# A change to a kernel

A Trainium2 kernel in Tile. Each change is traced through the code before it is run; then its result is given, and at the end why.

## The inputs

The reference program's inputs, by name, type and shape:

~~~text
L0_attn_hidden_states: float32 [8, 256, 256]
L0_attn_Wq: float32 [2048, 256]
L0_attn_Wk: float32 [2048, 256]
L0_attn_Wv: float32 [2048, 256]
L0_attn_Wg: float32 [2048, 256]
L0_attn_Wo: float32 [256, 2048]
L0_attn_Ws1: float32 [16, 256]
L0_attn_Ws2: float32 [1024, 16]
L0_attn_bs2: float32 [1024]
L0_attn_g_norm_weight: float32 [128]
L0_ffn_gate_W_packed: int32 [2048, 128]
L0_ffn_gate_scales: float32 [2048, 8]
L0_ffn_up_W_packed: int32 [2048, 128]
L0_ffn_up_scales: float32 [2048, 8]
L0_ffn_down_W_packed: int32 [256, 1024]
L0_ffn_down_scales: float32 [256, 64]
~~~

## The kernel

This version passes the check below. Lines that stand in the diff are not repeated here, as marked.

~~~python
from contextlib import ExitStack
import numpy as np
import concourse.bass as bass
import concourse.tile as tile
from concourse import mybir
from concourse._compat import with_exitstack
from concourse.masks import make_identity, make_upper_triangular
F32 = mybir.dt.float32
I32 = mybir.dt.int32
AF = mybir.ActivationFunctionType
ALU = mybir.AluOpType
AX = mybir.AxisListType
PSUM = bass.MemoryType.PSUM
P = 128
B, T, D = 8, 256, 256
H, DK, M = 16, 128, 64
MLP = 2048
NQ = MLP // 32 // 8
NTOK = B * T
G = 512
NG = NTOK // G
TC = G // P
EPS = 1e-5
CLAMP = 32.0
# ... lines 25 to 30 stand in the diff
    const = ctx.enter_context(tc.tile_pool(name="const", bufs=1))
# ... lines 32 to 42 stand in the diff
    mask = const.tile([P, 3 * P], F32, tag="mask", name="mask")
    tri, ones = mask[:, 0:P], mask[:, P : 2 * P]
    nhalf = const.tile([P, TC], F32, tag="nhalf", name="nhalf")
    bm2 = const.tile([P, 1], F32, tag="bm2", name="bm2")
    bm6 = const.tile([P, 1], F32, tag="bm6", name="bm6")
    cos = const.tile([P, T], F32, tag="cos", name="cos")
    sin = const.tile([P, T], F32, tag="sin", name="sin")
    w_s1 = const.tile([P, 2, 64], F32, tag="w_s1", name="w_s1")
    w_s2 = const.tile([64, H * M], F32, tag="w_s2", name="w_s2")
    one_at = const.tile([64, 1], F32, tag="one_at", name="one_at")
    gw = const.tile([P, 1], F32, tag="gw", name="gw")
    w_o = const.tile([P, H, D], F32, tag="w_o", name="w_o")
    w_gate = const.tile([P, 2, MLP], F32, tag="w_gate", name="w_gate")
    w_up = const.tile([P, 2, MLP], F32, tag="w_up", name="w_up")
# ... lines 57 to 62 stand in the diff
            out=res[:, g * TC : (g + 1) * TC, :],
# ... lines 64 to 72 stand in the diff
    for r in (0, 32):
# ... lines 74 to 83 stand in the diff
    make_upper_triangular(nc, mask[:, 2 * P : 3 * P])
    nc.gpsimd.memset(nhalf, -0.5)
# ... lines 86 to 91 stand in the diff
        rstd = ln.tile([P, TC], F32, tag="rstd", name="rstd")
        for i in range(TC):
            nc.vector.bn_stats(st[:, i, :], res[:, g * TC + i, :])
# ... lines 95 to 100 stand in the diff
                nc.vector.tensor_scalar(
                    xn[:, i, :], res[:, g * TC + h + i, :], mv[:, h + i, 0:1],
                    rstd[:, h + i : h + i + 1], ALU.subtract, ALU.mult,
                )
            yield
            ps = bank()
            for c in range(2):
                for i in range(2):
                    nc.tensor.transpose(
                        ps[:, (2 * c + i) * P : (2 * c + i + 1) * P], xn[:, i, c::2], ident
# ... lines 111 to 195 stand in the diff
                    ffn_down(g, q, i)
# ... lines 197 to 202 stand in the diff
        for h in range(0, H, 4):
            nc.sync.dma_start(out=w_o[:, h : h + 4, :], in_=a["wo"][:, h : h + 4, :])
            nc.gpsimd.tensor_scalar(
                w_o[:, h : h + 4, :], w_o[:, h : h + 4, :], gw, 0.5, ALU.mult, ALU.mult
            )
    def low_rank(g):
        rT = p1.tile([64, G], F32, tag="rT", name="rT")
        ps = bank()
        for c in range(2):
            nc.tensor.matmul(
                ps[0:64, :], lhsT=w_s1[:, c, :], rhs=xT[:, c, g * G : (g + 1) * G],
                start=c == 0, stop=c == 1,
# ... lines 215 to 241 stand in the diff
            nc.tensor.matmul(ps[:, ts], lhsT=rT[0:17, ts], rhs=w_s2[0:17, ms], start=True, stop=True)
# ... lines 243 to 311 stand in the diff
                )
                nc.tensor.matmul(
                    ok[:, 2 * b + 1, mj], lhsT=at[:, P : 2 * P], rhs=es[:, 2 * b, mj],
                    start=True, stop=False,
                )
                nc.tensor.matmul(
# ... lines 318 to 486 stand in the diff
        np.arange(0, DK, 2, dtype=np.float32) / np.float32(DK)
    )
    ang = (pos[None, :] * inv[:, None].astype(np.float32)).astype(np.float32)
    c, s = np.cos(ang).astype(np.float32), np.sin(ang).astype(np.float32)
    return np.concatenate([c, c]), np.concatenate([-s, s])
def _layout(x):
    c = np.ascontiguousarray
    half = MLP // 2
    def pairs(ws):
        w = np.stack([w.T.reshape(P, 2, H // 2, 2 * DK) for w in ws])
        return c(w.transpose(3, 1, 0, 2, 4))
    def packed_in(w):
        return c(w.reshape(half, 2, -1).transpose(2, 1, 0).reshape(-1, MLP))
    cos, sin = _tables()
    n = {k: np.asarray(v) for k, v in x.items()}
    at, ff = "L0_attn_", "L0_ffn_"
    return {
        "x": c(n[at + "hidden_states"].reshape(NTOK, D)),
        "wqkvg": pairs([n[at + w] for w in ("Wq", "Wk", "Wv", "Wg")]),
        "wo": c(n[at + "Wo"].T.reshape(H, DK, D).transpose(1, 0, 2)),
        "ws1": c(np.pad(n[at + "Ws1"].T.reshape(P, 2, 1, 16), [(0, 0)] * 3 + [(0, 16)]).repeat(2, 2).reshape(P, 128)),
        "one_at": (np.arange(64) % 32 == 16).astype(np.float32).reshape(64, 1),
        "ws2": c(n[at + "Ws2"].T),
        "bs2": c(n[at + "bs2"].reshape(1, H * M)),
        "gw": c(n[at + "g_norm_weight"].reshape(DK, 1)),
        "gate": packed_in(n[ff + "gate_W_packed"]),
        "gate_s": packed_in(n[ff + "gate_scales"]),
        "up": packed_in(n[ff + "up_W_packed"]),
        "up_s": packed_in(n[ff + "up_scales"]),
        "down": c(n[ff + "down_W_packed"].T.reshape(8, P, D).transpose(1, 0, 2).reshape(P, MLP)),
        "down_s": c(n[ff + "down_scales"].T.reshape(8, NQ, D).transpose(1, 0, 2).reshape(NQ, MLP)),
        "cos": c(cos),
        "sin": c(sin),
    }
def kernel(**inputs):
    import concourse.bacc as bacc
    from concourse.bass_utils import run_bass_kernel_spmd
    nc = bacc.Bacc("TRN2", target_bir_lowering=False, num_devices=1)
    arrays, aps = {}, {}
    for name, v in _layout(inputs).items():
        key = f"in_{name}_dram"
        arrays[key] = v
        aps[name] = nc.dram_tensor(key, v.shape, mybir.dt.from_np(v.dtype), kind="ExternalInput").ap()
    out = nc.dram_tensor("out_0_dram", (NTOK, D), F32, kind="ExternalOutput").ap()
    with tile.TileContext(nc) as tc:
        layer_kernel(tc, aps, out)
    r = run_bass_kernel_spmd(nc, [arrays], core_ids=[0])
    return r.results[0]["out_0_dram"].reshape(B, T, D)
~~~

## The check

Each version is built for the chip and then run in the instruction-level simulator with its race detector on. The run must end, and the outputs must be finite and agree with the reference within bounds. A version can fail by a data race, a semaphore race, a deadlock, NaN or inf, wrong values, a read of memory that it has not written, or a refusal by the build. The simulator fills memory that was never written with NaN and refuses most reads of bytes that still belong to an earlier tile. Tile gives a tile its slot at its first write; tiles of one tag take their slots in the order in which the code first writes them, while other ready work may be reordered; a deadlock over slots is found when the kernel is built. The race detector takes semaphore waits and drains, with what follows from them, as order. Queue order serves between TensorE's matmuls and transposes, except in the row-tile case below; on another engine it does not order a compute instruction's write after an earlier compute instruction's read, whatever the distance. It also counts as data races, when nothing orders them, two engines on one PSUM bank and 32-partition quadrant, reads included; two matmuls from different row tiles of one tiling mode into one bank and quadrant; and two Pool instructions in which different Q7 cores both read or both write the same 16 partitions, the cores being counted from each operand's start partition. A wait on an engine's compute instruction covers its earlier compute instructions. Most reads of SBUF or PSUM bytes last written under another tensor's name are refused, padding included.

## Change 1, to the kernel above

~~~diff
--- before.py
+++ after.py
@@ -25,6 +25,23 @@
 SCALE = DK ** -0.5
 GELU_C = 0.7978845608028654
 GELU_A = 0.044715
+POS = {
+    "scores": (0.0, 0.04),
+    "turn": 0.07,
+    "softmax": 0.15,
+    "weights": (0.19, 0.22),
+    "low": 0.2,
+    "states": 0.3,
+    "outputs": (0.3, 0.36),
+    "back": (0.55, 0.6),
+    "close": (0.1, 0.25),
+    "rope": (0.4, 0.5, 0.6, 0.7),
+    "sums": 0.55,
+    "vg": (0.12, 0.33, 0.45, 0.65),
+}
+NORMS = {1: 1, 3: 2, 5: 3}
+LAST = [1.8, 2.0]
+DUE = [3, 6, 6, 7, 8, 9, 10, 11, 12, 12, 13, 14, 15, 16, 17, 18, 18, 19, 20, 21, 22, 23, 24]
 @with_exitstack
 def layer_kernel(ctx: ExitStack, tc: tile.TileContext, a: dict, out: bass.AP):
     nc = tc.nc
@@ -32,11 +49,35 @@
     ps_p = ctx.enter_context(tc.tile_pool(name="ps", bufs=8, space=PSUM))
     ln = ctx.enter_context(tc.tile_pool(name="ln", bufs=1))
     ff = ctx.enter_context(tc.tile_pool(name="ff", bufs=2))
-    aw = ctx.enter_context(tc.tile_pool(name="aw", bufs=2))
+    de = ctx.enter_context(tc.tile_pool(name="de", bufs=1))
+    aw = ctx.enter_context(tc.tile_pool(name="aw", bufs=1))
     p1 = ctx.enter_context(tc.tile_pool(name="p1", bufs=1))
     p2 = ctx.enter_context(tc.tile_pool(name="p2", bufs=2))
+    chains = []
+    held = {}
+    def need(*gens):
+        while any(c in chains for c in gens):
+            tick()
+    def tick():
+        for c in list(chains):
+            if next(c, chains) is chains:
+                chains.remove(c)
+    def new(pool, shape, tag, bufs=1, dtype=F32):
+        users = held.setdefault(tag, [])
+        if len(users) >= bufs:
+            need(*users[-bufs])
+        t = pool.tile(shape, dtype, tag=tag, name=tag, bufs=bufs)
+        users.append([])
+        at_tag[id(t)] = t, users[-1]
+        return t
+    at_tag = {}
+    def chain(gen, *tiles):
+        chains.append(gen)
+        for t in tiles:
+            at_tag[id(t)][1].append(gen)
+        return gen
     def bank():
-        return ps_p.tile([P, 512], F32, tag="ps", name="ps")
+        return new(ps_p, [P, 512], "ps", 8)
     res = const.tile([P, NTOK // P, D], F32, tag="res", name="res")
     xT = const.tile([P, 2, NTOK], F32, tag="xT", name="xT")
     ident = const.tile([P, P], F32, tag="ident", name="ident")
@@ -57,6 +98,7 @@
     w_down = const.tile([P, 2, MLP], F32, tag="w_down", name="w_down")
     w_dn = w_down.rearrange("p n (c d) -> p (n c) d", d=D)
     steps = [(g, hp) for g in range(NG) for hp in range(H // 2)]
+    N = len(steps)
     wts = {}
     def load_x(g):
         nc.sync.dma_start(
@@ -64,9 +106,10 @@
             in_=a["x"][g * G : (g + 1) * G, :].rearrange("(i p) d -> p i d", p=P),
         )
     def load_w(n, k):
-        w = aw.tile([P, 2, 2, 2 * DK], F32, tag=f"wts{k}", name=f"wts{k}")
-        nc.sync.dma_start(out=w, in_=a["wqkvg"][steps[n][1]][:, k : k + 2])
-        wts[n, k] = w
+        if n < N:
+            w = aw.tile([P, 2, 2, 2 * DK], F32, tag=f"wts{k}", name=f"wts{k}")
+            nc.sync.dma_start(out=w, in_=a["wqkvg"][steps[n][1]][:, k : k + 2])
+            wts[n, k] = w
     load_x(0)
     nc.sync.dma_start(out=w_s1.rearrange("p c f -> p (c f)"), in_=a["ws1"])
     nc.sync.dma_start(out=one_at, in_=a["one_at"])
@@ -74,10 +117,9 @@
         nc.sync.dma_start(out=w_s2[r : r + 16, :], in_=a["ws2"])
         nc.sync.dma_start(out=w_s2[r + 16 : r + 17, :], in_=a["bs2"])
     load_w(0, 0)
-    load_w(0, 2)
     nc.sync.dma_start(out=cos, in_=a["cos"])
     nc.sync.dma_start(out=sin, in_=a["sin"])
-    load_w(1, 0)
+    load_w(0, 2)
     make_identity(nc, ident)
     nc.gpsimd.memset(ones, 1.0)
     make_upper_triangular(nc, mask[:, 0:P])
@@ -86,6 +128,7 @@
     nc.gpsimd.memset(bm2, -2.0)
     nc.gpsimd.memset(bm6, -6.0)
     ctx.enter_context(tc.manual_schedule())
+    normed = {}
     def norm(g):
         st = ln.tile([P, TC, 6], F32, tag="st", name="st")
         mv = ln.tile([P, TC, 2], F32, tag="mv", name="mv")
@@ -95,6 +138,7 @@
             nc.vector.bn_aggr(mv[:, i, :], st[:, i, :])
         nc.vector.tensor_scalar(rstd, mv[:, :, 1], EPS, None, ALU.add)
         nc.gpsimd.tensor_tensor(rstd, rstd, nhalf, ALU.pow)
+        yield
         for h in (0, 2):
             xn = ln.tile([P, 2, D], F32, tag="xn", name="xn")
             for i in range(2):
@@ -111,85 +155,131 @@
                     )
             t = g * G + h * P
             nc.scalar.copy(xT[:, :, t : t + 2 * P], ps.rearrange("p (c t) -> p c t", c=2))
+            yield
     LD, CH = 512, 256
-    def decode():
-        for name, w in (("gate", w_gate), ("up", w_up), ("down", w_down)):
-            for l in range(0, MLP, LD):
-                pks = ff.tile([P, LD], I32, tag="f", name="pk", bufs=8)
-                scs = ff.tile([P, LD], F32, tag="f", name="sc", bufs=8)
-                nc.sync.dma_start(out=pks, in_=a[name][:, l : l + LD])
-                for r in range(8):
-                    nc.sync.dma_start(
-                        out=scs[16 * r : 16 * r + 16, :],
-                        in_=a[name + "_s"][r : r + 1, l : l + LD].to_broadcast([16, LD]),
-                    )
-                for o in range(0, LD, CH):
-                    part(pks[:, o : o + CH], scs[:, o : o + CH], w[:, :, l + o : l + o + CH])
-                    yield
-    def part(pk, sc, w):
-        u = ff.tile([P, 2, CH], I32, tag="f", name="u", bufs=8)
-        sg = ff.tile([P, 2, CH], I32, tag="f", name="sg", bufs=8)
-        nc.vector.tensor_scalar(u[:, 0, :], pk, 7, None, ALU.bitwise_and)
-        nc.vector.tensor_scalar(u[:, 1, :], pk, 4, 7, ALU.logical_shift_right, ALU.bitwise_and)
-        nc.vector.tensor_scalar(sg[:, 0, :], pk, 8, 28, ALU.bitwise_and, ALU.logical_shift_left)
-        nc.vector.tensor_scalar(sg[:, 1, :], pk, 128, 24, ALU.bitwise_and, ALU.logical_shift_left)
-        ra = ff.tile([P, 2, CH], F32, tag="f", name="ra", bufs=8)
-        rb = ff.tile([P, 2, CH], F32, tag="f", name="rb", bufs=8)
-        nc.scalar.activation(ra, u, AF.Relu, bias=bm2, scale=0.5)
-        nc.scalar.activation(rb, u, AF.Relu, bias=bm6)
-        nc.gpsimd.tensor_tensor(ra, ra, rb, ALU.add)
-        nc.vector.scalar_tensor_tensor(rb, u, 0.5, ra, ALU.mult, ALU.add)
-        nc.gpsimd.tensor_tensor(rb, rb, sc.unsqueeze(1).to_broadcast([P, 2, CH]), ALU.mult)
-        nc.vector.tensor_tensor(w.bitcast(I32), rb.bitcast(I32), sg, ALU.bitwise_xor)
+    packed = {}
+    parts = []
+    def load_packed(m):
+        if m < 12:
+            q, name = m // 3, ("gate", "up", "down")[m % 3]
+            pk = new(de, [P, LD], "pk", 2, I32)
+            sc = new(de, [P, LD], "sc", 2)
+            def of_quarter(ap):
+                if name == "down":
+                    return ap[:, q * LD : (q + 1) * LD]
+                return ap.rearrange("p (o f) -> p o f", o=2)[:, :, q * CH : (q + 1) * CH]
+            shape = (lambda t: t) if name == "down" else (
+                lambda t: t.rearrange("p (o f) -> p o f", o=2)
+            )
+            nc.sync.dma_start(out=shape(pk), in_=of_quarter(a[name]))
+            for r in range(8):
+                s8 = of_quarter(a[name + "_s"])[r : r + 1]
+                nc.sync.dma_start(
+                    out=shape(sc[16 * r : 16 * r + 16, :]),
+                    in_=s8.to_broadcast([16] + list(s8.shape[1:])),
+                )
+            packed[m] = pk, sc
+    def decode_next():
+        m, o = len(parts) // 2, len(parts) % 2 * CH
+        if o == 0:
+            load_packed(m + 1)
+        q, w = m // 3, (w_gate, w_up, w_down)[m % 3]
+        pks, scs = packed[m]
+        pk, sc = pks[:, o : o + CH], scs[:, o : o + CH]
+        f = q * LD + o if m % 3 == 2 else o // CH * (MLP // 2) + q * CH
+        w = w[:, :, f : f + CH]
+        u, sg = (new(de, [P, 2, CH], k, 1, I32) for k in ("u", "sg"))
+        ra, rb = (new(de, [P, 2, CH], k, 1) for k in ("ra", "rb"))
+        def work():
+            nc.vector.tensor_scalar(u[:, 0, :], pk, 7, None, ALU.bitwise_and)
+            nc.vector.tensor_scalar(u[:, 1, :], pk, 4, 7, ALU.logical_shift_right, ALU.bitwise_and)
+            yield
+            nc.scalar.activation(ra, u, AF.Relu, bias=bm2, scale=0.5)
+            nc.scalar.activation(rb, u, AF.Relu, bias=bm6)
+            yield
+            nc.vector.tensor_scalar(sg[:, 0, :], pk, 8, 28, ALU.bitwise_and, ALU.logical_shift_left)
+            nc.vector.tensor_scalar(sg[:, 1, :], pk, 128, 24, ALU.bitwise_and, ALU.logical_shift_left)
+            nc.gpsimd.tensor_tensor(ra, ra, rb, ALU.add)
+            yield
+            nc.vector.scalar_tensor_tensor(rb, u, 0.5, ra, ALU.mult, ALU.add)
+            yield
+            nc.gpsimd.tensor_tensor(rb, rb, sc.unsqueeze(1).to_broadcast([P, 2, CH]), ALU.mult)
+            yield
+            yield
+            nc.vector.tensor_tensor(w.bitcast(I32), rb.bitcast(I32), sg, ALU.bitwise_xor)
+        parts.append(chain(work(), pks, scs, u, sg, ra, rb))
     inter = {}
-    left = [MLP // P // 4 + H // 2 // 2] * NG
-    def added(g, i):
-        done[g, i] = done.get((g, i), 0) + 1
-        if done[g, i] == left[g]:
-            t = g * TC + i
+    done = {}
+    left = 4 + H // 2 // 2
+    def added(t):
+        done[t] = done.get(t, 0) + 1
+        if done[t] == left:
             nc.sync.dma_start(
                 out=out[t * P : (t + 2) * P, :].rearrange("(i p) d -> p i d", p=P),
                 in_=res[:, t : t + 2, :],
             )
-    done = {}
+    def add_to(t, ps):
+        r = res[:, t : t + 2, :]
+        nc.vector.tensor_tensor(r, ps, r, ALU.add)
+        added(t)
+        yield
+    def blocks(q):
+        return (2 * q, 2 * q + 1, 2 * q + 8, 2 * q + 9)
     def ffn_block(g, n):
         gs = slice(g * G, (g + 1) * G)
         ns = slice(n * P, (n + 1) * P)
-        pg = bank()
+        if g == 0 and n < 8 and n % 2 == 0:
+            while len(parts) < 6 * (n // 2 + 1):
+                decode_next()
+                tick()
+            need(*parts)
+        pg = pgt = bank()
         for c in range(2):
             nc.tensor.matmul(
                 pg, lhsT=w_gate[:, c, ns], rhs=xT[:, c, gs], start=c == 0, stop=c == 1
             )
-        t = ff.tile([P, G], F32, tag="f", name="t", bufs=8)
-        nc.scalar.activation(t, pg, AF.Square)
-        nc.gpsimd.tensor_scalar(t, t, GELU_A, 1.0, ALU.mult, ALU.add)
-        nc.vector.tensor_tensor(t, pg, t, ALU.mult)
+        t = new(ff, [P, G], "t", 2)
+        def gated():
+            nc.scalar.activation(t, pg, AF.Square)
+            yield
+            nc.gpsimd.tensor_scalar(t, t, GELU_A, 1.0, ALU.mult, ALU.add)
+            yield
+            nc.vector.tensor_tensor(t, pg, t, ALU.mult)
+            yield
+            nc.scalar.activation(t, t, AF.Tanh, scale=GELU_C)
+            yield
+            nc.vector.scalar_tensor_tensor(t, t, 1.0, pg, ALU.add, ALU.mult)
+        first = chain(gated(), pgt, t)
         yield
         pu = bank()
         for c in range(2):
             nc.tensor.matmul(
                 pu, lhsT=w_up[:, c, ns], rhs=xT[:, c, gs], start=c == 0, stop=c == 1
             )
-        nc.scalar.activation(t, t, AF.Tanh, scale=GELU_C)
-        nc.vector.scalar_tensor_tensor(t, t, 1.0, pg, ALU.add, ALU.mult)
-        it = ff.tile([P, G], F32, tag="f", name="inter", bufs=8)
-        nc.vector.scalar_tensor_tensor(it, t, 0.5, pu, ALU.mult, ALU.mult)
-        inter[g, n] = it
+        it = new(ff, [P, G], "inter", 5)
+        def both():
+            while first in chains:
+                yield
+            nc.vector.scalar_tensor_tensor(it, t, 0.5, pu, ALU.mult, ALU.mult)
+            yield
+        inter[g, n] = it, chain(both(), t, it, pu)
     def ffn_down(g, q, i):
-        ps = bank().rearrange("p (i d) -> p i d", i=2)
+        need(*(inter[g, n][1] for n in blocks(q)))
+        pst = bank()
+        ps = pst.rearrange("p (i d) -> p i d", i=2)
         for k in range(2):
-            for n in range(4 * q, 4 * q + 4):
+            for n in blocks(q):
                 nc.tensor.matmul(
-                    ps[:, k, :], lhsT=inter[g, n][:, (i + k) * P : (i + k + 1) * P],
-                    rhs=w_dn[:, n, :], start=n % 4 == 0, stop=n % 4 == 3,
-                )
-        r = res[:, g * TC + i : g * TC + i + 2, :]
-        nc.vector.tensor_tensor(r, ps, r, ALU.add)
-        added(g, i)
+                    ps[:, k, :], lhsT=inter[g, n][0][:, (i + k) * P : (i + k + 1) * P],
+                    rhs=w_dn[:, n, :], start=n == 2 * q, stop=n == 2 * q + 9,
+                )
+        chain(add_to(g * TC + i, ps), pst)
     def ffn():
-        for g in range(NG):
-            for q in range(4):
-                for n in range(4 * q, 4 * q + 4):
+        for q in range(4):
+            for g in range(NG):
+                for _ in normed.pop(g, ()):
+                    pass
+                for n in blocks(q):
                     yield from ffn_block(g, n)
                     yield
                 for i in (0, 2):
@@ -197,6 +287,7 @@
                     yield
     cos_b = cos.unsqueeze(1).to_broadcast([P, 2, T])
     sin_b = sin.unsqueeze(1).to_broadcast([P, 2, T])
+    of = {n: {} for n in range(N)}
     rTs = {}
     def load_wo():
         nc.sync.dma_start(out=gw, in_=a["gw"])
@@ -215,27 +306,12 @@
             )
         nc.scalar.activation(rT, ps[0:64, :], AF.Identity, bias=one_at)
         rTs[g] = rT
-    def rope(w, gs, tag):
-        ps = bank()
-        for c in range(2):
-            nc.tensor.matmul(ps, lhsT=w[:, c, :], rhs=xT[:, c, gs], start=c == 0, stop=c == 1)
-        y = p2.tile([P, 2, T], F32, tag=tag, name=tag)
-        z = p2.tile([P, 2, T], F32, tag="z", name="z")
-        pv = ps.rearrange("p (b t) -> p b t", b=2)
-        nc.scalar.copy(z[0:64], pv[64:128])
-        nc.scalar.copy(z[64:128], pv[0:64])
-        nc.vector.tensor_tensor(y, pv, cos_b, ALU.mult)
-        nc.gpsimd.tensor_tensor(z, z, sin_b, ALU.mult)
-        nc.gpsimd.tensor_tensor(y, y, z, ALU.add)
-        return y
-    def project_qk(n):
+    def states(n):
         g, hp = steps[n]
-        gs = slice(g * G, (g + 1) * G)
         ms = slice(hp * P, (hp + 1) * P)
-        w, rT, to = wts[n, 0], rTs[g], of[n]
-        es = to["es"] = p2.tile([P, TC, P], F32, tag="es", name="es")
-        esT = to["esT"] = p2.tile([P, G], F32, tag="esT", name="esT", bufs=3)
-        enz = to["enz"] = p2.tile([P, TC, P], F32, tag="enz", name="enz")
+        rT, to = rTs[g], of[n]
+        es = to["es"] = new(p1, [P, TC, P], "es")
+        esT = to["esT"] = new(p2, [P, G], "esT", 2)
         ps, psT = bank(), bank()
         for i in range(TC):
             ts = slice(i * P, (i + 1) * P)
@@ -243,69 +319,108 @@
             nc.tensor.matmul(
                 psT[:, ts], lhsT=w_s2[32:49, ms], rhs=rT[32:49, ts], start=True, stop=True
             )
-        for t, q in ((es.rearrange("p i m -> p (i m)"), ps), (esT, psT)):
-            nc.vector.tensor_scalar(t, q, CLAMP, -CLAMP, ALU.min, ALU.max)
-            nc.scalar.activation(t, t, AF.Exp)
+        def work():
+            both = ((es.rearrange("p i m -> p (i m)"), ps), (esT, psT))
+            for t, q in both:
+                nc.vector.tensor_scalar(t, q, CLAMP, -CLAMP, ALU.min, ALU.max)
+            yield
+            for t, q in both:
+                nc.scalar.activation(t, t, AF.Exp)
+        to["states"] = chain(work(), ps, psT, es, esT)
+    def sums(n):
+        to = of[n]
+        need(to["states"])
+        es = to["es"]
+        enz = to["enz"] = new(p1, [P, TC, P], "enz")
+        pst = bank()
+        ps = pst.rearrange("p (i m) -> p i m", m=P)
+        nc.tensor.matmul(ps[:, 0::2, :], lhsT=tri, rhs=es[:, 0::2, :], start=True, stop=True)
+        nc.tensor.matmul(ps[:, 1::2, :], lhsT=ones, rhs=es[:, 0::2, :], start=True, stop=False)
+        nc.tensor.matmul(ps[:, 1::2, :], lhsT=tri, rhs=es[:, 1::2, :], start=False, stop=True)
+        def work():
+            for i in range(TC):
+                nc.vector.reciprocal(enz[:, i, :], ps[:, i, :])
+                yield
+        to["sums"] = chain(work(), pst, enz)
+    def rope(n, j, which):
+        g, hp = steps[n]
+        w = wts[n, 0][:, which, :, j * DK : (j + 1) * DK]
+        ps = bank()
+        for c in range(2):
+            nc.tensor.matmul(
+                ps, lhsT=w[:, c, :], rhs=xT[:, c, g * G : (g + 1) * G], start=c == 0, stop=c == 1
+            )
+        tag = "qk"[which]
+        y = new(p2, [P, 2, T], tag, 2)
+        z = new(p2, [P, 2, T], "z", 2)
+        pv = ps.rearrange("p (b t) -> p b t", b=2)
+        def work():
+            nc.scalar.copy(z[0:64], pv[64:128])
+            nc.scalar.copy(z[64:128], pv[0:64])
+            nc.vector.tensor_tensor(y, pv, cos_b, ALU.mult)
+            yield
+            nc.gpsimd.tensor_tensor(z, z, sin_b, ALU.mult)
+            nc.gpsimd.tensor_tensor(y, y, z, ALU.add)
+        of[n][tag, j] = y, chain(work(), ps, y, z)
+    def value(n, i):
+        to = of[n]
+        if i == 0:
+            to["v"] = new(p2, [P, TC, 2 * DK], "v", 2)
+        v, (pst, ps) = to["v"], vg(n, 0, i)
+        def work():
+            nc.scalar.copy(v[:, i : i + 2, :], ps)
+            yield
+        to["v", i] = chain(work(), pst, v)
+    def gate(n, i):
+        to = of[n]
+        if i == 0:
+            to["sg"] = new(p2, [P, TC, 2 * DK], "sgate", 2)
+        s, (pst, ps) = to["sg"][:, i : i + 2, :], vg(n, 1, i)
+        def work():
+            nc.scalar.activation(s, ps, AF.Tanh, scale=0.5)
+            yield
+            nc.vector.scalar_tensor_tensor(s, s, 1.0, ps, ALU.add, ALU.mult)
+        to["sg", i] = chain(work(), pst, to["sg"])
+    def vg(n, which, i):
+        g, w = steps[n][0], wts[n, 2]
+        pst = bank()
+        ps = pst.rearrange("p (i d) -> p i d", i=2)
+        for k in range(2):
+            tt = slice(g * G + (i + k) * P, g * G + (i + k + 1) * P)
+            for c in range(2):
+                nc.tensor.matmul(
+                    ps[:, k, :], lhsT=xT[:, c, tt], rhs=w[:, which, c, :],
+                    start=c == 0, stop=c == 1,
+                )
+        return pst, ps
+    def masked(ts, pss):
+        for t, ps in zip(ts, pss):
+            nc.vector.tensor_tensor(t, ps[:, 0 : 3 * P], mask, ALU.mult)
         yield
-        to["q"], to["k"] = [], []
-        for j in range(2):
-            js = slice(j * DK, (j + 1) * DK)
-            to["q"].append(rope(w[:, 0, :, js], gs, "q"))
-            yield
-            to["k"].append(rope(w[:, 1, :, js], gs, "k"))
-            yield
-            if j == 0:
-                ps = bank().rearrange("p (i m) -> p i m", m=P)
-                nc.tensor.matmul(ps[:, 0::2, :], lhsT=tri, rhs=es[:, 0::2, :], start=True, stop=True)
-                nc.tensor.matmul(ps[:, 1::2, :], lhsT=ones, rhs=es[:, 0::2, :], start=True, stop=False)
-                nc.tensor.matmul(ps[:, 1::2, :], lhsT=tri, rhs=es[:, 1::2, :], start=False, stop=True)
-                for i in range(TC):
-                    nc.vector.reciprocal(enz[:, i, :], ps[:, i, :])
-                yield
-    def project_vg(n):
-        g, hp = steps[n]
-        w, to = wts[n, 2], of[n]
-        v = to["v"] = p2.tile([P, TC, 2 * DK], F32, tag="v", name="v")
-        sg = to["sg"] = p2.tile([P, TC, 2 * DK], F32, tag="sgate", name="sgate")
-        for which in (0, 1):
-            for i in range(0, TC, 2):
-                ps = bank().rearrange("p (i d) -> p i d", i=2)
-                for k in range(2):
-                    tt = slice(g * G + (i + k) * P, g * G + (i + k + 1) * P)
-                    for c in range(2):
-                        nc.tensor.matmul(
-                            ps[:, k, :], lhsT=xT[:, c, tt], rhs=w[:, which, c, :],
-                            start=c == 0, stop=c == 1,
-                        )
-                if which == 0:
-                    nc.scalar.copy(v[:, i : i + 2, :], ps)
-                else:
-                    s = sg[:, i : i + 2, :]
-                    nc.scalar.activation(s, ps, AF.Tanh, scale=0.5)
-                    nc.vector.scalar_tensor_tensor(s, s, 1.0, ps, ALU.add, ALU.mult)
-                yield
-    def scores(n):
-        q, k = of[n]["q"], of[n]["k"]
-        ats = of[n]["at"] = {}
+    def scores(n, j):
+        (q, qc), (k, kc) = of[n]["q", j], of[n]["k", j]
+        need(qc, kc)
+        pss, ats = [], []
+        for b in range(2):
+            ps = bank()
+            nc.tensor.matmul(
+                ps[:, 0:T], lhsT=k[:, b, 0:P], rhs=q[:, b, :], start=True, stop=True
+            )
+            nc.tensor.matmul(
+                ps[:, T : T + P], lhsT=k[:, b, P:T], rhs=q[:, b, P:T], start=True, stop=True
+            )
+            pss.append(ps)
+            ats.append(new(p2, [P, 3 * P], "at", 5))
+        of[n]["at", j] = ats, chain(masked(ats, pss), *ats, *pss)
+    def softmax(n):
+        to = of[n]
+        need(to["at", 0][1], to["at", 1][1], to["sums"])
+        es, enz = to["es"], to["enz"]
+        okt = bank()
+        ok = okt.rearrange("p (i m) -> p i m", m=P)
         for j in range(2):
             for b in range(2):
-                ps = bank()
-                nc.tensor.matmul(
-                    ps[:, 0:T], lhsT=k[j][:, b, 0:P], rhs=q[j][:, b, :], start=True, stop=True
-                )
-                nc.tensor.matmul(
-                    ps[:, T : T + P], lhsT=k[j][:, b, P:T], rhs=q[j][:, b, P:T],
-                    start=True, stop=True,
-                )
-                at = p2.tile([P, 3 * P], F32, tag="at", name="at", bufs=5)
-                nc.vector.tensor_tensor(at, ps[:, 0 : 3 * P], mask, ALU.mult)
-                ats[j, b] = at
-    def softmax(n):
-        ats, es, enz = of[n]["at"], of[n]["es"], of[n]["enz"]
-        ok = bank().rearrange("p (i m) -> p i m", m=P)
-        for j in range(2):
-            for b in range(2):
-                at, mj = ats[j, b], slice(j * M, (j + 1) * M)
+                at, mj = to["at", j][0][b], slice(j * M, (j + 1) * M)
                 nc.tensor.matmul(
                     ok[:, 2 * b, mj], lhsT=at[:, 0:P], rhs=es[:, 2 * b, mj],
                     start=True, stop=True,
@@ -318,169 +433,194 @@
                     ok[:, 2 * b + 1, mj], lhsT=at[:, 2 * P : 3 * P], rhs=es[:, 2 * b + 1, mj],
                     start=False, stop=True,
                 )
-        pr = of[n]["pr"] = p1.tile([P, TC * 2, M], F32, tag="pr", name="pr")
+        pr = to["pr"] = new(p1, [P, TC * 2, M], "pr")
         prf = pr.rearrange("p k m -> p (k m)")
         enzf = enz.rearrange("p i m -> p (i m)")
-        mx = p2.tile([P, TC * 2], F32, tag="mx", name="mx")
-        sm = p2.tile([P, TC * 2], F32, tag="smx", name="smx")
-        nc.vector.tensor_tensor(prf, ok.rearrange("p i m -> p (i m)"), enzf, ALU.mult)
-        nc.vector.tensor_reduce(mx, pr, AX.X, ALU.max)
-        nc.gpsimd.tensor_tensor(
-            pr, pr, mx.unsqueeze(2).to_broadcast([P, TC * 2, M]), ALU.subtract
-        )
-        nc.scalar.activation(prf, prf, AF.Exp, scale=SCALE)
-        nc.vector.tensor_reduce(sm, pr, AX.X, ALU.add)
-        nc.vector.reciprocal(sm, sm)
-        nc.gpsimd.tensor_tensor(prf, prf, enzf, ALU.mult)
-        nc.vector.tensor_tensor(
-            pr, pr, sm.unsqueeze(2).to_broadcast([P, TC * 2, M]), ALU.mult
-        )
+        mx = new(p2, [P, TC * 2], "mx", 2)
+        sm = new(p2, [P, TC * 2], "smx", 2)
+        eps = to["eps"] = new(p2, [P, TC * 2], "eps", 2)
+        def work():
+            nc.vector.tensor_tensor(prf, ok.rearrange("p i m -> p (i m)"), enzf, ALU.mult)
+            nc.vector.tensor_reduce(mx, pr, AX.X, ALU.max)
+            yield
+            nc.gpsimd.tensor_tensor(
+                pr, pr, mx.unsqueeze(2).to_broadcast([P, TC * 2, M]), ALU.subtract
+            )
+            yield
+            nc.scalar.activation(prf, prf, AF.Exp, scale=SCALE)
+            yield
+            nc.vector.tensor_reduce(sm, pr, AX.X, ALU.add)
+            nc.vector.scalar_tensor_tensor(eps, sm, EPS, sm, ALU.mult, ALU.mult)
+            yield
+            nc.gpsimd.tensor_tensor(prf, prf, enzf, ALU.mult)
+        to["softmax"] = chain(work(), okt, enz, pr, mx, sm, eps)
     def turn(n):
-        prf = of[n]["pr"].rearrange("p k m -> p (k m)")
+        to = of[n]
+        need(to["softmax"])
+        prf = to["pr"].rearrange("p k m -> p (k m)")
         ps = bank()
         for i in range(TC):
             nc.tensor.transpose(ps[:, i * P : (i + 1) * P], prf[:, i * P : (i + 1) * P], ident)
-        prT = of[n]["prT"] = p1.tile([P, G], F32, tag="prT", name="prT")
-        nc.scalar.copy(prT, ps)
-    def weights(n):
-        prT, esT = of[n]["prT"], of[n]["esT"]
-        wt = of[n]["wt"] = {}
+        prT = to["prT"] = new(p1, [P, G], "prT")
+        def work():
+            nc.scalar.copy(prT, ps)
+            yield
+        to["turn"] = chain(work(), ps, prT, to["pr"])
+    def weights(n, b):
+        to = of[n]
+        need(to["turn"])
+        prT, esT = to["prT"], to["esT"]
+        pss, wt = [bank(), bank()], []
+        t0 = b * T
+        for j in range(2):
+            wt.append(new(p2, [P, 3 * P], "at", 5))
+        for j in range(2):
+            mj = slice(j * M, (j + 1) * M)
+            nc.tensor.matmul(
+                pss[j][:, 0:T], lhsT=esT[mj, t0 : t0 + P], rhs=prT[mj, t0 : t0 + T],
+                start=True, stop=True,
+            )
+            nc.tensor.matmul(
+                pss[j][:, T : T + P], lhsT=esT[mj, t0 + P : t0 + T], rhs=prT[mj, t0 + P : t0 + T],
+                start=True, stop=True,
+            )
+        to["wt", b] = wt, chain(masked(wt, pss), *wt, *pss)
+    def outputs(n, j):
+        to = of[n]
+        need(to["wt", 0][1], to["wt", 1][1], *(to[k, i] for k in ("v", "sg") for i in (0, 2)))
+        v, sg, eps = to["v"], to["sg"], to["eps"]
+        pot = bank()
+        po = pot.rearrange("p (i d) -> p i d", d=DK)
         for b in range(2):
-            for j in range(2):
-                mj, t0 = slice(j * M, (j + 1) * M), b * T
-                ps = bank()
-                nc.tensor.matmul(
-                    ps[:, 0:T], lhsT=esT[mj, t0 : t0 + P], rhs=prT[mj, t0 : t0 + T],
-                    start=True, stop=True,
-                )
-                nc.tensor.matmul(
-                    ps[:, T : T + P], lhsT=esT[mj, t0 + P : t0 + T], rhs=prT[mj, t0 + P : t0 + T],
-                    start=True, stop=True,
-                )
-                wt[j, b] = p2.tile([P, 3 * P], F32, tag="at", name="wt", bufs=5)
-                nc.vector.tensor_tensor(wt[j, b], ps[:, 0 : 3 * P], mask, ALU.mult)
-    def outputs(n):
-        wt, v, sg = of[n]["wt"], of[n]["v"], of[n]["sg"]
-        ogs = of[n]["og"] = []
-        for j in range(2):
-            po = bank().rearrange("p (i d) -> p i d", d=DK)
-            for b in range(2):
-                w = wt[j, b]
-                v0 = v[:, 2 * b, j * DK : (j + 1) * DK]
-                v1 = v[:, 2 * b + 1, j * DK : (j + 1) * DK]
-                nc.tensor.matmul(po[:, 2 * b, :], lhsT=w[:, 0:P], rhs=v0, start=True, stop=True)
-                nc.tensor.matmul(
-                    po[:, 2 * b + 1, :], lhsT=w[:, P : 2 * P], rhs=v0, start=True, stop=False
-                )
-                nc.tensor.matmul(
-                    po[:, 2 * b + 1, :], lhsT=w[:, 2 * P : 3 * P], rhs=v1, start=False, stop=True
-                )
-            ss = p2.tile([P, TC], F32, tag="ss", name="ss")
-            og = p2.tile([P, TC, DK], F32, tag="og", name="og")
+            w = to["wt", b][0][j]
+            v0 = v[:, 2 * b, j * DK : (j + 1) * DK]
+            v1 = v[:, 2 * b + 1, j * DK : (j + 1) * DK]
+            nc.tensor.matmul(po[:, 2 * b, :], lhsT=w[:, 0:P], rhs=v0, start=True, stop=True)
+            nc.tensor.matmul(
+                po[:, 2 * b + 1, :], lhsT=w[:, P : 2 * P], rhs=v0, start=True, stop=False
+            )
+            nc.tensor.matmul(
+                po[:, 2 * b + 1, :], lhsT=w[:, 2 * P : 3 * P], rhs=v1, start=False, stop=True
+            )
+        ss = new(p2, [P, TC], "ss", 2)
+        og = new(p2, [P, TC, DK], "og", 2)
+        def work():
             for i in range(TC):
                 nc.scalar.activation(
                     og[:, i, :], po[:, i, :], AF.Square, accum_out=ss[:, i : i + 1]
                 )
-            nc.vector.tensor_scalar(ss, ss, 1.0 / DK, EPS, ALU.mult, ALU.add)
+            yield
+            nc.vector.scalar_tensor_tensor(ss, ss, 1.0 / DK, eps[:, j::2], ALU.mult, ALU.add)
             nc.gpsimd.tensor_tensor(ss, ss, nhalf, ALU.pow)
+            yield
+            yield
             for i in range(TC):
                 nc.vector.scalar_tensor_tensor(
                     og[:, i, :], po[:, i, :], ss[:, i : i + 1],
                     sg[:, i, j * DK : (j + 1) * DK], ALU.mult, ALU.mult,
                 )
-            ogs.append(og)
-    def turn_back(n):
-        ogT = of[n]["ogT"] = []
-        for j in range(2):
-            ps = bank()
-            for i in range(TC):
-                nc.tensor.transpose(ps[:, i * P : (i + 1) * P], of[n]["og"][j][:, i, :], ident)
-            to = p2.tile([P, G], F32, tag="ogT", name="ogT", bufs=4)
-            nc.scalar.copy(to, ps)
-            ogT.append(to)
-    def close(n):
+        to["og", j] = og, chain(work(), pot, ss, og, eps, sg)
+    def turn_back(n, j):
+        og, c = of[n]["og", j]
+        need(c)
+        ps = bank()
+        for i in range(TC):
+            nc.tensor.transpose(ps[:, i * P : (i + 1) * P], og[:, i, :], ident)
+        ogT = new(p2, [P, G], "ogT", 4)
+        def work():
+            nc.scalar.copy(ogT, ps)
+            yield
+        of[n]["ogT", j] = ogT, chain(work(), ps, ogT)
+    def close(n, i):
         g, hp = steps[n]
-        ogT = of[n - 1]["ogT"] + of[n]["ogT"]
-        for i in range(0, TC, 2):
-            ps = bank().rearrange("p (i d) -> p i d", i=2)
-            for k in range(2):
-                for hh in range(4):
-                    nc.tensor.matmul(
-                        ps[:, k, :], lhsT=ogT[hh][:, (i + k) * P : (i + k + 1) * P],
-                        rhs=w_o[:, (hp // 2) * 4 + hh, :], start=hh == 0, stop=hh == 3,
-                    )
-            r = res[:, g * TC + i : g * TC + i + 2, :]
-            nc.vector.tensor_tensor(r, ps, r, ALU.add)
-            added(g, i)
-            yield
-    N = len(steps)
-    of = {n: {} for n in range(N)}
-    DEC, FIRST = 3, 8
+        ogT = [of[m]["ogT", j] for m in (n - 1, n) for j in range(2)]
+        need(*(c for _, c in ogT))
+        pst = bank()
+        ps = pst.rearrange("p (i d) -> p i d", i=2)
+        for k in range(2):
+            for hh in range(4):
+                nc.tensor.matmul(
+                    ps[:, k, :], lhsT=ogT[hh][0][:, (i + k) * P : (i + k + 1) * P],
+                    rhs=w_o[:, (hp // 2) * 4 + hh, :], start=hh == 0, stop=hh == 3,
+                )
+        chain(add_to(g * TC + i, ps), pst)
+    FIRST = 2
     banks = NG * (MLP // P * 2 + 8)
-    weight = [0.0] * FIRST + [1.0] * (N - 1 - FIRST) + [1.5, 2.0]
-    decoding, feeding = decode(), ffn()
-    fed = 0
+    weight = [0.0] * FIRST + [1.0] * (N - 1 - FIRST) + LAST
+    feeding = ffn()
+    due = DUE
+    def norm_part(it):
+        next(it, None)
     for _ in norm(0):
         pass
+    load_packed(0)
     low_rank(0)
-    for _ in project_qk(0):
-        pass
+    states(0)
+    tick()
+    for j in range(2):
+        for which in range(2):
+            rope(0, j, which)
+            tick()
+            if j == 0 and which == 1:
+                sums(0)
+                tick()
+    load_w(1, 0)
     load_wo()
-    closing = iter(())
+    fed = 0
+    norms = {}
+    sent = 0
     for n in range(N + 1):
-        side = []
-        if n + 2 < N:
-            load_w(n + 2, 0)
-        if n + 1 < N:
-            load_w(n + 1, 2)
+        at = []
+        def put(place, f, *args):
+            at.append((place, len(at), f, args))
         if n < N:
             g, hp = steps[n]
-            if g + 1 < NG:
-                if hp == 0:
-                    load_x(g + 1)
-                if hp == 5:
-                    side += [norm(g + 1)] * 3
+            if n + 1 < N:
                 if hp == 7:
-                    low_rank(g + 1)
-        if n + 1 < N:
-            side += [project_qk(n + 1)] * 6
-        if n < N:
-            side += [project_vg(n)] * 4
+                    put(POS["low"], low_rank, g + 1)
+                put(POS["states"], states, n + 1)
+                for k, (j, which) in enumerate(((0, 0), (0, 1), (1, 0), (1, 1))):
+                    put(POS["rope"][k], rope, n + 1, j, which)
+                put(POS["rope"][3], load_w, n + 2, 0)
+                put(POS["sums"], sums, n + 1)
+            for k, (f, i) in enumerate(((value, 0), (value, 2), (gate, 0), (gate, 2))):
+                put(POS["vg"][k], f, n, i)
+            put(POS["vg"][3], load_w, n + 1, 2)
+            for j in range(2):
+                put(POS["scores"][j], scores, n, j)
+            put(POS["softmax"], softmax, n)
+            gn = NORMS.get(n)
+            if gn:
+                put(0.0, load_x, gn)
+                it = norm(gn)
+                normed[gn] = it
+                for k in range(5):
+                    put(0.3 + 0.12 * k, norm_part, it)
+        if n:
+            put(POS["turn"], turn, n - 1)
+            for k in range(2):
+                put(POS["weights"][k], weights, n - 1, k)
+                put(POS["outputs"][k], outputs, n - 1, k)
+                put(POS["back"][k], turn_back, n - 1, k)
+            if n % 2 == 1 and n > 1:
+                for k in range(2):
+                    put(POS["close"][k], close, n - 2, 2 * k)
+            if n == N:
+                for k in range(2):
+                    put(2.0, close, N - 1, 2 * k)
         upto = round(banks * sum(weight[: n + 1]) / sum(weight))
-        extra = [closing] * 2 + [feeding] * (upto - fed) + [decoding] * (DEC * (n < FIRST))
+        for k in range(upto - fed):
+            put((k + 0.5) / (upto - fed), lambda: next(feeding, None))
         fed = upto
-        closing = iter(())
-        mixed = [((i + 0.5) / len(x), k, x[i]) for k, x in enumerate((extra, side)) for i in range(len(x))]
-        order = [x for _, _, x in sorted(mixed, key=lambda e: e[:2])]
-        sent = 0
-        def fill(share):
-            nonlocal sent
-            upto = round(share * len(order))
-            for x in order[sent:upto]:
-                next(x, None)
-            sent = max(sent, upto)
-        if n < N:
-            scores(n)
-        fill(0.12)
-        if n:
-            turn(n - 1)
-        fill(0.2)
-        if n < N:
-            softmax(n)
-        fill(0.4)
-        if n:
-            weights(n - 1)
-        fill(0.52)
-        if n:
-            outputs(n - 1)
-        fill(0.9)
-        if n:
-            turn_back(n - 1)
-        fill(1.0)
-        if n and (n - 1) % 2 == 1:
-            closing = close(n - 1)
-    for _ in closing:
-        pass
+        upto = due[n] if n < len(due) else 24
+        for k in range(sent, upto):
+            put((k - sent + 0.3) / (upto - sent), lambda k=k: k < len(parts) or decode_next())
+        sent = max(sent, upto)
+        for _, _, f, args in sorted(at, key=lambda e: e[:2]):
+            f(*args)
+            tick()
+    while chains:
+        tick()
 def _tables():
     pos = np.arange(T, dtype=np.float32)
     inv = np.float32(1.0) / np.float32(10000.0) ** (
~~~

### Trace

1. The diff in order.
 - Tables `POS`, `NORMS`, `LAST`, `DUE`: plain numbers.
 - Pools: `de` added, `aw` to one buffer; `new`, `chain`, `tick`, `need` added; `bank()` goes through `new` with 8 slots.
 - `load_w` guarded; start-up DMA order changed.
 - `norm` gains yields.
 - Decoding is by quarters: tags pk, sc, u, sg, ra, rb.
 - FFN: tags t (2) and inter (5), blocks `(2q, 2q+1, 2q+8, 2q+9)`.
 - Attention: `states`, `sums`, `rope`, `value`, `gate`, `scores`, `softmax`, `turn`, `weights`, `outputs`, `turn_back`, `close` become parts with deferred chains; es and enz drop to one slot, esT to two; new tile `eps`.
 - Main loop sorts calls by place and ticks after each.

2. Space, in bytes per partition. The six 16384 tiles of const give 98304; ident 512, mask 1536, cos and sin 2048, w_s1 512, w_s2 4096: 107008, plus five tiny tiles at 32 each: 107168. ln: 2048 + about 192. de: 8 x 2048 = 16384. ff: 7 x 2048 = 14336. aw: 8192. p1 (rT, es, enz, pr, prT): 10240. p2: q, k, z 12288, esT 4096, v 8192, sgate 8192, at 7680, og 4096, ogT 8192 = 52736, plus about 256. Total about 211552. The Trainium skill gives about 208 KiB usable, 212992. The large tiles sum to what they did before (de +16, ff -2, aw -8, p1 +4, p2 -10 KiB). It fits.

3. Slot handling. `new` does `need(*users[-bufs])`, which finishes emitting the chains of the tile being replaced. Direct matmul reads are not in those lists. Could a reader be emitted after the replacing tile's first write, so that the release never comes? The tags with such reads are checked next.

4. Tag at, 5 slots. Step n: scores make tiles 1 to 4 at 0.0 and 0.04; softmax reads all four at 0.15; weights make 5, 6 at 0.19 and 7, 8 at 0.22. Tile 6 replaces 1, already read. Tiles 5 to 8 are read by outputs at 0.3 and 0.36. The next step's tile 9 replaces 4 and tile 10 replaces 5, both read. Step 0 has only scores, step 32 only weights. Closed by the `POS` order.

5. One-slot tiles. es(n+1) comes at 0.3, while sums(n) ran a step earlier and softmax(n) at 0.15. enz(n+1) comes at 0.55; softmax(n)'s chain lists enz, so `need` drains its last multiply. pr(n) comes at 0.15, after turn(n-1) at 0.07, whose chain lists `to["pr"]`. prT(n-1) at 0.07 follows weights(n-2). rT(g+1) at 0.2 with hp 7 follows the last states of group g, emitted at hp 6. All reads precede.

6. Two and more slots. esT(n+1) at 0.3 replaces esT(n-1), read by weights at 0.22. q and k of n+1 at 0.4 onward follow scores at 0.04. v and sgate of n replace those of n-2, finished in step n-1. og is read by the transposes at 0.55 and 0.6, before the next outputs. ogT, 4 slots: in odd step n, close(n-2) reads n-3 and n-2 at 0.1 and 0.25, and turn_back(n-1) writes at 0.55. At n = 32, close(31) stands at 2.0, after turn_back(31). inter: four tiles, two `ffn_down`, then four; the sixth replaces the first, read by both downs.

7. Weights with one buffer. `load_w(n + 2, 0)` stands at 0.7 but is put after rope (1,1), so the index sorts it later; `load_w(n + 1, 2)` follows gate(n, 2) likewise. `load_w(1, 0)` follows the start-up ropes. Reads precede the overwrite, and Tile supplies the waits.

8. Can a tick re-enter a running generator? Chain bodies call neither `new` nor `need`; `feeding` and `norm` are not in `chains`. `both()` spins only while `first` is in `chains`, and `first` advances every tick. `at_tag` keeps each tile alive, so ids do not repeat.

9. PSUM banks. Every bank with deferred readers is named in its chain (`pst`, `okt`, `pot`, `pgt`); low_rank and norm read theirs at once. In weights, rows 0:64 and 64:128 are different row tiles, but go to `pss[0]` and `pss[1]`; states likewise uses ps and psT. The Trainium skill forbids row tiles sharing a bank at the same time; that is avoided. In rope, ScalarE and VectorE both read one bank of one tile; Tile serializes this pair. Groups inside one bank finish before the next start flag clears bits.

10. Decoding. Gate quarter q covers columns q*256 and 1024 + q*256, that is blocks 2q, 2q+1, 2q+8, 2q+9; `f = o // CH * 1024 + q * CH` matches for o = 0 and 256. Down: columns q*512 to q*512+511 of both halves give w_dn rows 2q, 2q+1, 2q+8, 2q+9. The scale DMA fills [16, 2, 256] from [1, 2, 256], all 128 rows over 8 trips. `load_packed(m+1)` replaces m-1 after its chains. Before the first block of quarter q, parts reach 6(q+1) and `need(*parts)` runs. m = 12 is guarded. Written before read.

11. FFN count. Yields: 16 groups x (8 + 2) = 160 = `banks`. Weights are 2 + 29 + 2 = 33 = N + 1 entries, so the last `upto` is 160. Norm has 5 yields (one, then two per half) and 5 parts, so norm(1) ends in step 1; group 1's FFN starts around step 4, and `normed.pop` would finish it anyway. low_rank(1) runs at n = 7. Residual adds on a group follow its norm.

12. Numbers. The division by sm is gone: is the result the same? pr rows are tokens, so the output row is sm times larger; `eps = EPS * sm * sm` and `ss/DK + eps` give the same normalized value. Index k = 2i + j, and `eps[:, j::2]` picks i = 0..3, shape [P, 4]. sm lies between 1 and 64, so nothing overflows. Output counts: 4 downs plus 4 closes = `left` 8. Operand order and engines are legal: VectorE takes at most one PSUM tensor, and Pool reads SBUF only.

13. Weighing: no fault met. The riskiest access is the at tile reused in weights, whose earlier reads lie outside any chain; the order of `POS["softmax"]` 0.15 before 0.19, with `need` draining the masks, closes it. The thin space margin comes second and sums below the limit. The forecast is a pass.

Verdict before the run: it passes the check (chance of passing: 85 in 100).

### Result

The version passed the check.

## Why change 1 passed

A near version read memory that it had not written, or went out of bounds:

~~~text
RuntimeError: Attempt to read data for sbuf tensor w_down_95 (id: 22) accessed memory that's uninitialized
~~~

From that version to this one (the hunks that bear on the fault; 4 others are left out):

~~~diff
--- before.py
+++ after.py
@@ -165,12 +165,21 @@
             pk = new(de, [P, LD], "pk", 2, I32)
             sc = new(de, [P, LD], "sc", 2)
-            nc.sync.dma_start(out=pk, in_=a[name][:, q * LD : (q + 1) * LD])
+            def of_quarter(ap):
+                if name == "down":
+                    return ap[:, q * LD : (q + 1) * LD]
+                return ap.rearrange("p (o f) -> p o f", o=2)[:, :, q * CH : (q + 1) * CH]
+            shape = (lambda t: t) if name == "down" else (
+                lambda t: t.rearrange("p (o f) -> p o f", o=2)
+            )
+            nc.sync.dma_start(out=shape(pk), in_=of_quarter(a[name]))
             for r in range(8):
+                s8 = of_quarter(a[name + "_s"])[r : r + 1]
                 nc.sync.dma_start(
-                    out=sc[16 * r : 16 * r + 16, :],
-                    in_=a[name + "_s"][r : r + 1, q * LD : (q + 1) * LD].to_broadcast([16, LD]),
+                    out=shape(sc[16 * r : 16 * r + 16, :]),
+                    in_=s8.to_broadcast([16] + list(s8.shape[1:])),
                 )
             packed[m] = pk, sc
-    def decode(m, o):
+    def decode_next():
+        m, o = len(parts) // 2, len(parts) % 2 * CH
         if o == 0:
             load_packed(m + 1)
@@ -178,5 +187,6 @@
         pks, scs = packed[m]
         pk, sc = pks[:, o : o + CH], scs[:, o : o + CH]
-        w = w[:, :, q * LD + o : q * LD + o + CH]
+        f = q * LD + o if m % 3 == 2 else o // CH * (MLP // 2) + q * CH
+        w = w[:, :, f : f + CH]
         u, sg = (new(de, [P, 2, CH], k, 1, I32) for k in ("u", "sg"))
         ra, rb = (new(de, [P, 2, CH], k, 1) for k in ("ra", "rb"))
@@ -214,9 +224,14 @@
         added(t)
         yield
+    def blocks(q):
+        return (2 * q, 2 * q + 1, 2 * q + 8, 2 * q + 9)
     def ffn_block(g, n):
         gs = slice(g * G, (g + 1) * G)
         ns = slice(n * P, (n + 1) * P)
-        if g == 0 and n % 4 == 0:
-            need(*(c for (q, _, _), c in parts.items() if q == n // 4))
+        if g == 0 and n < 8 and n % 2 == 0:
+            while len(parts) < 6 * (n // 2 + 1):
+                decode_next()
+                tick()
+            need(*parts)
         pg = pgt = bank()
         for c in range(2):
@@ -250,12 +265,12 @@
         inter[g, n] = it, chain(both(), t, it, pu)
     def ffn_down(g, q, i):
-        need(*(inter[g, n][1] for n in range(4 * q, 4 * q + 4)))
+        need(*(inter[g, n][1] for n in blocks(q)))
         pst = bank()
         ps = pst.rearrange("p (i d) -> p i d", i=2)
         for k in range(2):
-            for n in range(4 * q, 4 * q + 4):
+            for n in blocks(q):
                 nc.tensor.matmul(
                     ps[:, k, :], lhsT=inter[g, n][0][:, (i + k) * P : (i + k + 1) * P],
-                    rhs=w_dn[:, n, :], start=n % 4 == 0, stop=n % 4 == 3,
+                    rhs=w_dn[:, n, :], start=n == 2 * q, stop=n == 2 * q + 9,
                 )
         chain(add_to(g * TC + i, ps), pst)
@@ -265,5 +280,5 @@
                 for _ in normed.pop(g, ()):
                     pass
-                for n in range(4 * q, 4 * q + 4):
+                for n in blocks(q):
                     yield from ffn_block(g, n)
                     yield
~~~

The easiest place to break was decoding by quarters: `w_dn` regroups `w_down` as rows of 256 columns, eight rows per half, so 512 decoded columns of both halves give rows 2q, 2q+1, 2q+8 and 2q+9.

The near version wrote `w[:, :, q * LD + o : q * LD + o + CH]` for all three weights, yet `ffn_down` walked `range(4 * q, 4 * q + 4)`. For gate and up, block n is columns 128n, so that range matched. For down at q = 0 it read rows 0 to 3, and rows 2 and 3 are columns 512 to 1023, which quarter 1 decodes.

By the printed counts the first `ffn_down` falls in step 3, where `DUE` has allowed 7 parts; down's quarter 1 is the eleventh and twelfth. The message names `w_down`, which fits. The old `need` drained only parts already in `parts`, so it could not help.

Here `blocks(q)` returns `(2 * q, 2 * q + 1, 2 * q + 8, 2 * q + 9)`, and gate and up move to columns q*256 and 1024 + q*256 to suit. `while len(parts) < 6 * (n // 2 + 1)` emits all six parts first.

The deciding rule, that a read needs an earlier write, is the checker's, shown by the message; the row map comes from the code.

On a chip. No chip run of this version is shown, and a pass in the simulator leaves that open.

The trace in hindsight. The forecast was right. Step 10 decided it: it derived the down rows from the columns, matched them with `blocks(q)`, and found the six-part loop ahead of the first block of each quarter. The recount gives about 211,500 bytes against about 208 KiB, 160 yields against `banks` of 160, 33 weights, and `left` of 8, all as written. Step 13 named the at tile as the riskiest access, while the near run failed on `w_down`; step 10 had already closed that. The pass settles, for the checker, the thin space margin of step 2 and the slot order of steps 4 to 6. The use of about 208 KiB as the limit rests on the skill page.

To carry over. When a weight is decoded piece by piece alongside its first use, map each piece's columns through the reader's rearranged view, separately for each weight. Then check that the wait covers pieces not yet emitted as well as those started.
